# A change to a kernel

A Trainium2 kernel in Tile for eight cores. Each change is traced through the code before it is run; then its result is given, and at the end why.

## The inputs

From the reference program:

~~~python
kernel_name = 'mk_cond_resid_d2_seqx_r2_06663a'
~~~

The reference program's inputs, by name, type and shape, before any split over the cores:

~~~text
x: bfloat16 [32, 128, 512]
cond_2048: bfloat16 [32, 1024]
L0_cond_q_weight: bfloat16 [512, 512]
L0_cond_k_weight: bfloat16 [512, 512]
L0_cond_v_weight: bfloat16 [512, 512]
L0_cond_w_weight: bfloat16 [512, 512]
L0_cond_u_weight: bfloat16 [512, 512]
L1_cond_W_in: bfloat16 [2048, 512]
L1_cond_W_conv: bfloat16 [1024, 1, 4]
L1_cond_b_conv: bfloat16 [1024]
L1_cond_ln_g: bfloat16 [1024]
L1_cond_ln_b: bfloat16 [1024]
L1_cond_W_xproj: bfloat16 [48, 1024]
L1_cond_W_dt: bfloat16 [16, 16]
L1_cond_b_dt: bfloat16 [16]
L1_cond_A_log: bfloat16 [16]
L1_cond_D: bfloat16 [1024]
L1_cond_W_out: bfloat16 [512, 1024]
~~~

## The kernel

This version passes the check below.

~~~python
from concourse import mybir, bass
from concourse.dve_ops import TENSOR_ADD_SAT
dt = mybir.dt
ALU = mybir.AluOpType
AF = mybir.ActivationFunctionType
AX = mybir.AxisListType
BF, F32, F16, I32 = dt.bfloat16, dt.float32, dt.float16, dt.int32
ET = mybir.EngineType
P = 128
B = 4
T = 128
NTOK = B * T
CH = 16
NCH = T // CH
TL = 32
NM = T // TL
NT = TL * B
def input_shard_spec():
    d8 = ("core_a", "core_b", "hbm")
    return {"x": (d8, None, None), "cond_2048": (d8, None)}
def kernel(tc, ins, outs):
    nc = tc.nc
    out = outs[0]
    sb_cm = tc.sbuf_pool(name="sb", bufs=1)
    ps_cm = tc.psum_pool(name="ps", bufs=1)
    with sb_cm as sb, ps_cm as ps, nc.allow_low_precision(reason="0/1 masks, max rounded to bf16"):
        cur = [sb]
        def S(shape, d, name, tag=None, bufs=1):
            return cur[0].tile(shape, d, name=name, tag=tag or name, bufs=bufs)
        cnt = [0]
        ROT = ["mm", "w", "mm", "y", "mm", "w", "mm", "y"]
        NB = {"mm": 4, "w": 2, "y": 2}
        def PS(shape, d=F32, tag=None):
            if tag is None:
                tag = ROT[cnt[0] % 8]
                cnt[0] += 1
            return ps.tile(shape, d, name="ps_" + tag, tag=tag, bufs=NB[tag])
        mm = nc.tensor.matmul
        V, G, A = nc.vector, nc.gpsimd, nc.scalar
        ms = tc.manual_schedule(engines={ET.PE, ET.Activation, ET.DVE, ET.Pool})
        ms.__enter__()
        A.preload_act_table_set("natural_log_exp_and_others")
        cnd = S([P, 1024], BF, "cnd")
        WT = {"w": S([P, 4, 512], BF, "WTw")}
        WinT = S([P, 4, 2048], BF, "WinT")
        WxT = S([P, 8, 48], BF, "WxT")
        WoT = S([P, 8, 512], BF, "WoT")
        vecr = S([P, P], BF, "vecr")
        wxdt = S([16, 1024], BF, "wxdt")
        wcn = S([8, 512], BF, "wcn")
        outT = S([P, 4, T, B], BF, "outT")
        tu2 = S([P, 4, T, B], BF, "tu2")
        V.memset(vecr[:], 0.0)
        l0 = tc.sbuf_pool(name="l0", bufs=1)
        lp = l0.__enter__()
        x_sb = lp.tile([P, B, 512], BF, name="x_sb")
        cn4 = lp.tile([B, 1024], BF, name="cn4")
        nc.sync.dma_start(out=cn4[:], in_=ins["cond_2048"][:, :])
        nc.sync.dma_start(out=x_sb[:], in_=ins["x"].rearrange("b t h -> t b h"))
        for k in ("q", "k", "v", "u", "w"):
            if k != "w":
                WT[k] = lp.tile([P, 4, 512], BF, name="WT" + k)
            nc.sync.dma_start_transpose(out=WT[k][:], in_=ins[f"L0_cond_{k}_weight"][:, :])
        for i, k in enumerate(("ln_g", "ln_b", "D", "b_conv")):
            nc.sync.dma_start(out=vecr[8 * i:8 * i + 8, :], in_=ins["L1_cond_" + k].rearrange("(j p) -> j p", p=P))
        nc.sync.dma_start(out=vecr[32:33, 0:16], in_=ins["L1_cond_A_log"].rearrange("(a d) -> a d", a=1))
        nc.sync.dma_start(out=vecr[33:34, 0:16], in_=ins["L1_cond_b_dt"].rearrange("(a d) -> a d", a=1))
        nc.sync.dma_start(out=vecr[64:80, 0:16], in_=ins["L1_cond_W_dt"][:, :])
        nc.sync.dma_start(out=wxdt[:], in_=ins["L1_cond_W_xproj"][32:48, :])
        nc.sync.dma_start(out=wcn[:], in_=ins["L1_cond_W_conv"].rearrange("(j p) o k -> j (p o k)", p=P))
        nc.sync.dma_start_transpose(out=WinT[:], in_=ins["L1_cond_W_in"][:, :])
        nc.sync.dma_start_transpose(out=WxT[:], in_=ins["L1_cond_W_xproj"][:, :])
        nc.sync.dma_start_transpose(out=WoT[:], in_=ins["L1_cond_W_out"][:, :])
        onesf = S([P, P], F32, "onesf")
        V.memset(onesf[:], 1.0)
        V.memset(cnd[:], 0.0)
        identf = S([P, P], F32, "identf")
        G.affine_select(out=identf[:], in_=onesf[:], pattern=[[-1, P]], base=0, channel_multiplier=1,
                        compare_op=ALU.is_equal, fill=0.0)
        ident = S([P, P], BF, "ident")
        V.tensor_copy(ident[:], identf[:])
        V.tensor_copy(cnd[0:B, :], cn4[:])
        onesm = S([P, P], BF, "onesm")
        V.memset(onesm[:], 1.0 / 1024)
        m8 = S([P, 2, 4], BF, "m8")
        tmask = S([P, CH], F32, "tmask")
        pair = S([P, 2, 64], F32, "pair")
        selc = S([P, 4], BF, "selc")
        sel = S([P, 4, P], BF, "sel")
        rep = S([16, 8, 16], BF, "rep")
        m32 = S([P, 32], F32, "m32")
        one1 = S([1, 1], F32, "one1")
        V.memset(one1[:], 1.0)
        bias2 = S([P, 1024], BF, "bias2")
        G.memset(bias2[:], 0.0)
        hot = S([P, B], BF, "hot")
        phalf = S([P, 2], F32, "phalf")
        V.memset(phalf[:], 0.5)
        negm = []
        for b in range(B):
            n = S([P, 4, 32], BF, f"negm{b}")
            V.memset(n[:], 0.0)
            negm.append(n)
        V.tensor_reduce(selc[:], identf[:].rearrange("p (j r) -> p r j", j=4)[:, 0:4, :], axis=AX.X, op=ALU.add)
        V.tensor_reduce(m8[:], identf[:].rearrange("p (b h d) -> p h b d", b=4, h=2), axis=AX.X, op=ALU.add)
        V.tensor_reduce(tmask[:], identf[:].rearrange("p (h t b) -> p t h b", h=2, b=4), axis=AX.XY, op=ALU.add)
        for h in range(2):
            V.tensor_reduce(pair[:, h, :], identf[:].rearrange("p (h n) -> p n h", h=2), axis=AX.X, op=ALU.add)
        V.tensor_reduce(m32[:], identf[:].rearrange("p (b n) -> p n b", b=4), axis=AX.X, op=ALU.add)
        G.tensor_copy(sel[:], selc[:].unsqueeze(2).to_broadcast([P, 4, P]))
        V.tensor_tensor(hot[:], ident[:, 0:B], ident[:, 4:5].to_broadcast([P, B]), op=ALU.add)
        G.tensor_copy(rep[:], ident[0:16, 0:16].unsqueeze(1).to_broadcast([16, 8, 16]))
        cur[0] = lp
        xn0T = S([P, 4, B, T], BF, "xn0T")
        xT = S([P, 4, T, B], BF, "xT")
        mv0 = S([P, B, 2], F32, "mv0")
        sq = {}
        pcT = PS([P, 8, B])
        for j in range(8):
            mm(pcT[:, j, :], cnd[:, 128 * j:128 * j + 128], ident[:, 0:B], start=True, stop=True)
        s2 = S([P, 8, B], BF, "s2")
        A.activation(s2[:], pcT[:], AF.Square)
        cTa = sb.tile([P, 8, B], F32, name="cTa")
        A.copy(cTa[:], pcT[:])
        xs = []
        cbs = []
        for b in range(B):
            pc = PS([P, 512])
            mm(pc[:], ident[:, b:b + 1].to_broadcast([P, P]), cnd[:, 0:512], start=True, stop=True)
            cb = S([P, 512], BF, "cb", bufs=4)
            A.copy(cb[:], pc[:])
            cbs.append(cb)
        st0 = []
        for b in range(B):
            x_ = S([P, 512], BF, f"xs{b}")
            (V if b < 2 else G).tensor_tensor(x_[:], x_sb[:, b, :], cbs[b][:], op=ALU.mult)
            xs.append(x_)
            st0.append(S([P, 6], F32, "st0", bufs=4))
            if b > 0:
                V.bn_stats(st0[b - 1][:], xs[b - 1][:])
        V.bn_stats(st0[3][:], xs[3][:])
        for b in range(B):
            V.bn_aggr(mv0[:, b, :], st0[b][:])
        ve0 = S([P, B], F32, "ve0")
        V.tensor_scalar_add(ve0[:], mv0[:, :, 1], 1e-5)
        def square(k, e):
            g_ = k in ("u", "w")
            sq[k] = S([P, 4, 512], BF, "sq" + k, tag="sqg" if g_ else "sqw", bufs=2 if g_ else 3)
            if e is A:
                A.activation(sq[k][:], WT[k][:], AF.Square)
            else:
                e.tensor_tensor(sq[k][:], WT[k][:], WT[k][:], op=ALU.mult)
        for b in range(B):
            pt = PS([P, 4, P], BF)
            for j in range(4):
                nc.tensor.transpose(pt[:, j, :], x_sb[:, b, 128 * j:128 * j + 128], ident[:])
            A.copy(xT[:, :, :, b], pt[:])
        ln0 = S([P, B], F32, "ln0")
        A.activation(ln0[:], ve0[:], AF.Ln)
        rs0 = S([P, B], F32, "rs0")
        A.activation(rs0[:], ln0[:], AF.Exp, scale=-0.5)
        def warm(n, cols=512):
            p = PS([P, 512])
            for _ in range(n):
                mm(p[:, 0:cols], ident[:], cnd[:, 0:cols], start=True, stop=True)
        warm(8)
        xn0s = []
        for b in range(B):
            xn0 = S([P, 512], BF, "xn0", bufs=4)
            V.tensor_scalar(xn0[:], xs[b][:], mv0[:, b, 0:1], rs0[:, b:b + 1], op0=ALU.subtract, op1=ALU.mult)
            xn0s.append(xn0)
        for b in range(B):
            pt = PS([P, 4, P], BF)
            for j in range(4):
                nc.tensor.transpose(pt[:, j, :], xn0s[b][:, 128 * j:128 * j + 128], ident[:])
            if b % 2 == 1:
                A.copy(xn0T[:, :, b, :], pt[:])
            else:
                V.tensor_copy(xn0T[:, :, b, :], pt[:])
        square("q", V)
        square("k", V)
        square("v", A)
        square("u", G)
        square("w", G)
        dcs = {}
        def dcoef_mm(ks):
            pd = PS([P, len(ks), 4, B])
            for i, k in enumerate(ks):
                o0 = 0 if k in ("q", "k", "v") else 4
                for ob in range(4):
                    for j in range(4):
                        mm(pd[:, i, ob, :], sq[k][:, j, 128 * ob:128 * ob + 128], s2[:, o0 + j, :], start=(j == 0), stop=(j == 3))
            return pd
        def dcoef_ev(ks, nm, pd):
            n = len(ks)
            de = S([P, n, 4, B], F32, "de" + nm)
            V.tensor_scalar_add(de[:], pd[:], 1e-8)
            dl = S([P, n, 4, B], F32, "dl" + nm)
            A.activation(dl[:], de[:], AF.Ln)
            dd = sb.tile([P, n, 4, B], F32, name="dd" + nm)
            A.activation(dd[:], dl[:], AF.Exp, scale=-0.5)
            for i, k in enumerate(ks):
                dcs[k] = dd[:, i]
        qT = S([P, 4, B, T], BF, "qT")
        kT = S([P, 4, B, T], BF, "kT")
        vsT = S([P, 4, T, B], BF, "vsT")
        vaug = S([P, B, 16, 33], BF, "vaug")
        G.memset(vaug[:, :, :, 32:33], 1.0)
        dqk = S([P, 4, B], F32, "dqk")
        sv = S([P, 4, B], F32, "sv")
        def proj(k, ob):
            p = PS([P, B, T])
            for j in range(4):
                mm(p[:], WT[k][:, j, 128 * ob:128 * ob + 128], xn0T[:, j, :, :], start=(j == 0), stop=(j == 3))
            return p
        def lprep():
            cur[0] = sb
            pv = PS([P, P], BF)
            nc.tensor.transpose(pv[:], vecr[:], ident[:])
            vecb = S([P, 80], BF, "vecb")
            A.copy(vecb[:], pv[:, 0:80])
            pwc = PS([P, 4, 8], BF)
            for k in range(4):
                nc.tensor.transpose(pwc[:, k, :], wcn[:, :].rearrange("j (p k) -> j k p", k=4)[:, k, :], ident[0:8, 0:8])
            wconv = S([P, 4, 8], BF, "wconv")
            A.copy(wconv[:], pwc[:])
            pab = PS([P, 2])
            mm(pab[:], rep[:].rearrange("p a b -> p (a b)"), vecb[0:16, 32:34], start=True, stop=True)
            ab = S([P, 2], F32, "ab")
            A.copy(ab[:], pab[:])
            dcv = S([P, 8, 4, P], BF, "dcv")
            for j in range(8):
                G.tensor_tensor(dcv[:, j, :, :], ident[:].unsqueeze(1).to_broadcast([P, 4, P]),
                                wconv[:, :, j].unsqueeze(2).to_broadcast([P, 4, P]), op=ALU.mult)
            dgm = S([P, 8, P], BF, "dgm")
            G.tensor_tensor(dgm[:], ident[:].unsqueeze(1).to_broadcast([P, 8, P]),
                            vecb[:, 0:8].unsqueeze(2).to_broadcast([P, 8, P]), op=ALU.mult)
            cur[0] = lp
            return vecb, wconv, ab, dcv, dgm
        def bprep():
            swt = S([P, 8], F32, "swt")
            V.tensor_reduce(swt[:], wconv[:].rearrange("p k j -> p j k"), axis=AX.X, op=ALU.add)
            bt2 = S([P, 8, 5], BF, "bt2")
            V.tensor_tensor(bt2[:, :, 0:4], cTa[:], swt[:].unsqueeze(2).to_broadcast([P, 8, B]), op=ALU.mult)
            V.tensor_copy(bt2[:, :, 4], vecb[:, 24:32])
            return bt2
        def bprep2():
            pb2 = PS([P, 1024], BF)
            for j in range(8):
                nc.tensor.transpose(pb2[0:5, 128 * j:128 * j + 128], bt2[:, j, :], ident[:])
            A.copy(bias2[0:5, :], pb2[0:5, :])
        for ob in range(4):
            pk_ = proj("k", ob)
            pq_ = proj("q", ob)
            if ob == 0:
                pd = dcoef_mm(("q", "k"))
                dcoef_ev(("q", "k"), "qk", pd)
                V.scalar_tensor_tensor(dqk[:], dcs["q"], 32.0 ** -0.5, dcs["k"], op0=ALU.mult, op1=ALU.mult)
            if ob == 2:
                pd = dcoef_mm(("v",))
                dcoef_ev(("v",), "v", pd)
                V.tensor_tensor(sv[:], dcs["v"], cTa[:, 4:8, :], op=ALU.mult)
            A.copy(kT[:, ob, :, :], pk_[:])
            V.tensor_tensor(qT[:, ob, :, :], pq_[:], dqk[:, ob, :].unsqueeze(2).to_broadcast([P, B, T]), op=ALU.mult)
            if ob == 1:
                vecb, wconv, ab, dcv, dgm = lprep()
                bt2 = bprep()
            if ob == 2:
                dcoef_ev(("u", "w"), "uw", dcoef_mm(("u", "w")))
        def smax(b):
            ps4 = [PS([P, 4, P]) for _ in range(4)]
            for i in range(4):
                for j in range(4):
                    r = slice(32 * j, 32 * j + 32)
                    mm(ps4[j][:, i, :], qT[r, i, b, :], kT[r, i, b, :], start=True, stop=True)
            return ps4
        def smred(b, ps4, js=range(4)):
            for j in js:
                V.tensor_reduce(negm[b][:, j, 0:4], ps4[j][:], axis=AX.X, op=ALU.max, negate=True)
        nmTs = {}
        def nmt(b):
            pn = PS([P, P], BF)
            nc.tensor.transpose(pn[:], negm[b][:].rearrange("p j r -> p (j r)"), ident[:])
            nmT = S([P, P], BF, "nmT", bufs=2)
            V.tensor_copy(nmT[:], pn[:])
            nmTs[b] = nmT
        def vproj(ob):
            p = proj("v", ob)
            for b in range(B):
                A.activation(vsT[:, ob, :, b], p[:, b, :], AF.Copy, scale=sv[:, ob, b:b + 1])
        smred(0, smax(0))
        vproj(0)
        vproj(1)
        smred(1, smax(1))
        vproj(2)
        nmt(0)
        sm2 = smax(2)
        vproj(3)
        smred(2, sm2, (0, 1))
        nmt(1)
        smred(2, sm2, (2, 3))
        cur[0] = sb
        bbc = S([P, 512], BF, "bbc")
        dbc = S([P, 512], BF, "dbc")
        for tl, k in ((bbc, "ln_b"), (dbc, "D")):
            for h in range(2):
                nc.sync.dma_start(out=tl[64 * h:64 * h + 64, :],
                                  in_=ins["L1_cond_" + k].rearrange("(h f) -> h f", h=2)[h:h + 1, :].to_broadcast([64, 512]))
        wr = S([P, 8, 3, 16], BF, "wr")
        wg = S([P, 8, 3, 16], BF, "wg")
        wg4 = S([P, 8, 3, P], BF, "wg4")
        def wprep():
            pw = PS([P, 8, 16])
            for j in range(8):
                mm(pw[:, j, :], wxdt[:, 128 * j:128 * j + 128], vecb[0:16, 64:80], start=True, stop=True)
            G.tensor_copy(wr[:, :, 0:2, :].rearrange("p a q d -> p a (q d)"), WxT[:, :, 0:32])
            A.copy(wr[:, :, 2, :], pw[:])
            G.tensor_tensor(wg[:].rearrange("p a q d -> p a (q d)"), wr[:].rearrange("p a q d -> p a (q d)"),
                            vecb[:, 0:8].unsqueeze(2).to_broadcast([P, 8, 48]), op=ALU.mult)
            G.tensor_copy(wg4[:].rearrange("p a q (r d) -> p (a q) r d", d=16),
                          wg[:].rearrange("p a q d -> p (a q) d").unsqueeze(2).to_broadcast([P, 24, 8, 16]))
        cst = S([P, 4], F32, "cst")
        acol = S([P, 1], F32, "acol")
        def cprep():
            pk = PS([P, 3, 32])
            for j in range(8):
                mm(pk[:].rearrange("p q (h d) -> p q h d", h=2), vecb[:, 8 + j:9 + j].to_broadcast([P, P]), wr[:, j, :, :].unsqueeze(2).to_broadcast([P, 3, 2, 16]), start=(j == 0), stop=(j == 7))
            pkm = S([P, 3, 32], F32, "pkm")
            V.tensor_tensor(pkm[:], pk[:], m32[:].unsqueeze(1).to_broadcast([P, 3, 32]), op=ALU.mult)
            V.tensor_reduce(cst[:, 0:3], pkm[:], axis=AX.X, op=ALU.add)
            V.tensor_tensor(cst[:, 3:4], cst[:, 2:3], ab[:, 1:2], op=ALU.add)
        wprep()
        cur[0] = lp
        def vtr(b):
            pt = PS([P, 16, 32], BF)
            for ob in range(4):
                nc.tensor.transpose(pt[:, 4 * ob:4 * ob + 4, :].rearrange("p a d -> p (a d)"), vsT[:, ob, :, b], ident[:])
            V.tensor_copy(vaug[:, b, :, 0:32], pt[:])
        def upart(ob):
            p = PS([P, T, B])
            for j in range(4):
                mm(p[:], WT["u"][:, j, 128 * ob:128 * ob + 128], vsT[:, j, :, :], start=(j == 0), stop=(j == 3))
            tv = S([P, T, B], BF, "tv", bufs=2)
            V.tensor_tensor(tv[:], p[:], dcs["u"][:, ob, :].unsqueeze(1).to_broadcast([P, T, B]), op=ALU.mult)
            G.tensor_tensor(tu2[:, ob, :, :], tv[:], xT[:, ob, :, :], op=ALU.add)
        def attn(b):
            nmT = nmTs[b]
            ps4 = [PS([P, 4, P]) for _ in range(4)]
            for i in range(4):
                for j in range(4):
                    r = slice(32 * j, 32 * j + 32)
                    mm(ps4[j][:, i, :], sel[r, i, :], nmT[r, :], start=True, stop=False)
                for j in range(4):
                    r = slice(32 * j, 32 * j + 32)
                    mm(ps4[j][:, i, :], kT[r, i, b, :], qT[r, i, b, :], start=False, stop=True)
            pts = []
            for j in range(4):
                pT = S([P, 4, P], BF, "pT", bufs=8)
                A.activation(pT[:], ps4[j][:], AF.Exp)
                pts.append(pT)
            return pts
        aos = {}
        def av(b, pts):
            pos = [PS([P, 8, 33]), PS([P, 8, 33])]
            for j in range(4):
                for i in range(4):
                    h = 4 * i + j
                    mm(pos[h // 8][:, h % 8, :], pts[j][:, i, :], vaug[:, b, h, :], start=True, stop=True)
            ao = S([P, 16, 32], BF, "ao", bufs=2)
            rd = S([P, 16], F32, "rd", bufs=2)
            for hh in range(2):
                V.reciprocal(rd[:, 8 * hh:8 * hh + 8], pos[hh][:, :, 32])
            for hh in range(2):
                V.tensor_tensor(ao[:, 8 * hh:8 * hh + 8, :], pos[hh][:, :, 0:32],
                                rd[:, 8 * hh:8 * hh + 8].unsqueeze(2).to_broadcast([P, 8, 32]), op=ALU.mult)
            aos[b] = ao
        def aot(b):
            ao = aos[b]
            pt = PS([P, 4, P], BF)
            for ob in range(4):
                nc.tensor.transpose(pt[:, ob, :], ao[:, 4 * ob:4 * ob + 4, :].rearrange("p a d -> p (a d)"), ident[:])
            A.copy(outT[:, :, :, b], pt[:])
        pts = {0: attn(0)}
        upart(0)
        pts[1] = attn(1)
        vtr(0)
        vtr(1)
        nmt(2)
        smred(3, smax(3))
        av(0, pts[0])
        upart(1)
        pts[2] = attn(2)
        nmt(3)
        av(1, pts[1])
        aot(0)
        vtr(2)
        vtr(3)
        upart(2)
        pts[3] = attn(3)
        av(2, pts[2])
        aot(1)
        aot(2)
        av(3, pts[3])
        upart(3)
        aot(3)
        A.preload_act_table_set("silu_and_others")
        bprep2()
        cur[0] = sb
        cprep()
        cur[0] = lp
        dcw = dcs["w"]
        l0.__exit__(None, None, None)
        l1 = tc.sbuf_pool(name="l1", bufs=1, reuse_waits="tile")
        cur[0] = l1.__enter__()
        A.activation(acol[:], ab[:, 0:1], AF.Tanh)
        G.tensor_scalar_mul(acol[:], acol[:], -0.01)
        x1T = S([P, 4, T, B], BF, "x1T")
        xr = S([P, 8, 3 + T, B], BF, "xr")
        for t in range(3):
            A.mul(xr[:, :, t, :], cTa[:], -1.0)
        zer = S([P, TL], F32, "zer")
        G.memset(zer[:], 0.0)
        Pc = S([P, T], F32, "Pc")
        bnd = S([P, 2, T], F32, "bnd")
        xcs = {}
        data = {}
        def rsq(e, v, y, t):
            e.tensor_scalar(y.bitcast(I32), v.bitcast(I32), -0.5, 1597463007.0, op0=ALU.mult, op1=ALU.add)
            yield
            for _ in range(2):
                if e is V:
                    V.scalar_tensor_tensor(t, y, -0.5, y, op0=ALU.mult, op1=ALU.mult)
                    yield
                    V.tensor_tensor(t, t, v, op=ALU.mult)
                    yield
                    V.scalar_tensor_tensor(y, t, 1.5, y, op0=ALU.add, op1=ALU.mult)
                    yield
                else:
                    e.tensor_tensor(t, y, y, op=ALU.mult)
                    e.tensor_tensor(t, t, v, op=ALU.mult)
                    e.tensor_scalar(t, t, -0.5, 1.5, op0=ALU.mult, op1=ALU.add)
                    e.tensor_tensor(y, y, t, op=ALU.mult)
        def front_a(m, split=False):
            E1 = V if m == 0 else G
            ts = slice(TL * m, TL * m + TL)
            p = PS([P, 4, TL, B], tag="mm")
            n = 0
            for ob in range(4):
                for j in range(4):
                    mm(p[:, ob, :, :], WT["w"][:, j, 128 * ob:128 * ob + 128], outT[:, j, ts, :], start=(j == 0), stop=(j == 3))
                    n += 1
                    if n % 6 == 0:
                        yield 600
            yield 400
            if m == 0:
                warm(6)
            tw = S([P, 4, TL, B], BF, "tw", bufs=1)
            V.tensor_tensor(tw[:], p[:], dcw.unsqueeze(2).to_broadcast([P, 4, TL, B]), op=ALU.mult)
            E1.tensor_tensor(x1T[:, :, ts, :], tw[:], tu2[:, :, ts, :], op=ALU.add)
            yield 3
            for gq in range(2):
                p = PS([P, 4, TL, B], tag="mm")
                n = 0
                for jj in range(4):
                    j = 4 * gq + jj
                    for i in range(4):
                        mm(p[:, jj, :, :], WinT[:, i, 128 * j:128 * j + 128], x1T[:, i, ts, :], start=(i == 0), stop=(i == 3))
                    n += 4
                    if jj in (0, 2):
                        yield 400 * (1 + jj // 2)
                if split:
                    yield 0
                A.copy(xr[:, 4 * gq:4 * gq + 4, 3 + TL * m:3 + TL * m + TL, :], p[:])
                yield 400
            yield 1
            xc = S([P, 8, TL, B], BF, "xc", bufs=2)
            xcs[m] = xc
            for gq in range(2):
                p = PS([P, 4, TL, B], tag="mm")
                n = 0
                for jj in range(4):
                    j = 4 * gq + jj
                    for k in range(4):
                        mm(p[:, jj, :, :], dcv[:, j, k, :], xr[:, j, TL * m + k:TL * m + k + TL, :], start=(k == 0), stop=False)
                    mm(p[:, jj, :, :], bias2[:, 128 * j:128 * j + 128], hot[:].unsqueeze(1).to_broadcast([P, TL, B]), start=False, stop=True)
                    n += 5
                    if jj in (0, 2):
                        yield 500 * (1 + jj // 2)
                if split:
                    yield 0
                A.activation(xc[:, 4 * gq:4 * gq + 4, :, :], p[:], AF.Silu)
                yield 500
        def head(m, px, tb2, rs, X2, XD, ss):
            ts = slice(TL * m, TL * m + TL)
            V.scalar_tensor_tensor(X2[:, 0, :], px[0][:], rs[:, 32:33], bbc[:], op0=ALU.mult, op1=ALU.add)
            th = S([P, TL], F32, "th", bufs=2)
            A.activation(th[:], tb2[:, 2, :], AF.Tanh, bias=cst[:, 3:4])
            ad = S([P, TL], F32, "ad", bufs=2)
            V.tensor_scalar(ad[:], th[:], acol[:], 1.0, op0=ALU.mult, op1=ALU.add)
            junk = S([P, 512], BF, "junk", bufs=1)
            A.activation(junk[:], X2[:, 0, :], AF.Square, accum_out=ss[:, 0:1])
            yield 0
            V.tensor_tensor_scan(Pc[:, ts], ad[:], zer[:], 1.0, op0=ALU.mult, op1=ALU.add)
            iP = S([P, TL], F32, "iP", bufs=2)
            V.reciprocal(iP[:], Pc[:, ts])
            bdT = S([P, TL], BF, "bdT", bufs=2)
            V.scalar_tensor_tensor(bdT[:], tb2[:, 0, :], cst[:, 0:1], iP[:], op0=ALU.add, op1=ALU.mult)
            bdx = S([P, 2, 2, CH, B], BF, "bdx", bufs=2)
            nv = S([P, 2], F32, "nv", bufs=2)
            nrm = S([P, 2], F32, "nrm", bufs=2)
            cTt = S([P, TL], BF, "cTt", bufs=2)
            Cm = S([P, TL, 2, 4], BF, "Cm", bufs=2)
            data[m] = (X2, XD, bdx, Cm, nrm)
            def bd(c):
                for h in range(2):
                    V.tensor_tensor(bdx[:, c, h], bdT[:, CH * c:CH * c + CH].unsqueeze(2).to_broadcast([P, CH, B]),
                                    m8[:, h, :].unsqueeze(1).to_broadcast([P, CH, B]), op=ALU.mult)
            def norm(c):
                pss = PS([P, 1], tag="mm")
                mm(pss[:], pair[:].rearrange("p h n -> p (h n)"), ss[:, c:c + 1], start=True, stop=True)
                V.tensor_scalar_min(nv[:, c:c + 1], pss[:], 1.0)
                G.tensor_tensor(nrm[:, c:c + 1], nv[:, c:c + 1], phalf[:, c:c + 1], op=ALU.pow)
            norm(0)
            bd(0)
            yield 0
            A.mul(bnd[:, 0, ts], iP[:], 10.0)
            A.mul(bnd[:, 1, ts], iP[:], -10.0)
            yield 0
            V.scalar_tensor_tensor(cTt[:], tb2[:, 1, :], cst[:, 1:2], Pc[:, ts], op0=ALU.add, op1=ALU.mult)
            G.tensor_tensor(XD[:, 0, :], X2[:, 0, :], dbc[:], op=ALU.mult)
            G.tensor_tensor(Cm[:].rearrange("p t a b -> p t (a b)"), cTt[:].unsqueeze(2).to_broadcast([P, TL, 8]),
                            m8[:].rearrange("p a b -> p (a b)").unsqueeze(1).to_broadcast([P, TL, 8]), op=ALU.mult)
            yield 0
            bd(1)
            V.scalar_tensor_tensor(X2[:, 1, :], px[1][:], rs[:, 33:34], bbc[:], op0=ALU.mult, op1=ALU.add)
            A.activation(junk[:], X2[:, 1, :], AF.Square, accum_out=ss[:, 1:2])
            yield 0
            norm(1)
            G.tensor_tensor(XD[:, 1, :], X2[:, 1, :], dbc[:], op=ALU.mult)
        def front_b(m):
            first = m == 0
            E1 = V if first else G
            ts = slice(TL * m, TL * m + TL)
            xc = xcs[m]
            p = PS([P, TL, B], tag="mm")
            for j in range(8):
                mm(p[:], onesm[:], xc[:, j, :, :], start=(j == 0), stop=(j == 7))
            mu = S([P, NT], BF, "mu", bufs=2)
            A.copy(mu[:], p[:].rearrange("p t b -> p (t b)"))
            yield 800
            xcc = S([P, 8, TL, B], BF, "xcc", bufs=2)
            xsq = S([P, 8, TL, B], BF, "xsq", bufs=2)
            for hh in range(2):
                js = slice(4 * hh, 4 * hh + 4)
                E1.tensor_tensor(xcc[:, js].rearrange("p a t b -> p a (t b)"), xc[:, js].rearrange("p a t b -> p a (t b)"),
                                 mu[:].unsqueeze(1).to_broadcast([P, 4, NT]), op=ALU.subtract)
            yield 2
            A.activation(xsq[:, 0:4], xcc[:, 0:4], AF.Square)
            yield 1
            if first:
                V.tensor_tensor(xsq[:, 4:8], xcc[:, 4:8], xcc[:, 4:8], op=ALU.mult)
            else:
                A.activation(xsq[:, 4:8], xcc[:, 4:8], AF.Square)
            yield 1
            pT4 = PS([P, 3, TL, B], tag="mm")
            def pj(q):
                for j in range(8):
                    mm(pT4[:, q], wg4[:, j, q, :], xcc[:, j, :, :], start=(j == 0), stop=(j == 7))
            pj(0)
            yield 800
            pvr = PS([P, TL, B], tag="mm")
            for j in range(8):
                mm(pvr[:], onesm[:], xsq[:, j, :, :], start=(j == 0), stop=(j == 7))
            vv = S([P, 34], F32, "vv", bufs=2)
            rs = S([P, 34], F32, "rs", bufs=2)
            tn = S([P, 34], F32, "tn", bufs=2)
            vrow = S([1, NT], F32, "vrow", bufs=2)
            A.copy(vrow[:], pvr[0:1].rearrange("p t b -> p (t b)"))
            for b in range(B):
                r = slice(32 * b, 32 * b + 32)
                if first:
                    V.tensor_scalar_add(vv[r, 0:32], pvr[r, :, b], 1e-5)
                else:
                    A.copy(vv[r, 0:32], pvr[r, :, b])
            yield 800
            prow = PS([P, 2], tag="mm")
            for c in range(2):
                for h in range(2):
                    mm(prow[64 * h:64 * h + 64, c:c + 1], vrow[:, 64 * c:64 * c + 64], one1[:], start=True, stop=True)
            pj(1)
            if first:
                ra = rsq(V, vv[:, 0:32], rs[:, 0:32], tn[:, 0:32])
                rb = rsq(V, vv[:, 32:34], rs[:, 32:34], tn[:, 32:34])
                next(ra)
                next(ra)
                V.tensor_scalar_add(vv[:, 32:34], prow[:], 1e-5)
                for _ in rb:
                    next(ra, None)
            else:
                A.copy(vv[:, 32:34], prow[:])
                E1.tensor_scalar_add(vv[:], vv[:], 1e-5)
                for _ in rsq(E1, vv[:], rs[:], tn[:]):
                    pass
            yield 800
            pj(2)
            yield 800
            tB = S([P, 3, TL], F32, "tB", bufs=2)
            for b in range(B):
                r = slice(32 * b, 32 * b + 32)
                A.copy(tB[r, :, :], pT4[r, 0:3, :, b])
            X2 = S([P, 2, 512], BF, "X2", bufs=2)
            XD = S([P, 2, 512], BF, "XD", bufs=2)
            ss = S([P, 2], F32, "ss", bufs=2)
            px = []
            for c in range(2):
                p = PS([P, 512], tag="mm")
                px.append(p)
                for h in range(2):
                    for j in range(4):
                        mm(p[64 * h:64 * h + 64, 128 * j:128 * j + 128],
                           xcc[:, 4 * h + j, CH * c:CH * c + CH, :].rearrange("p t b -> p (t b)"), dgm[:, 4 * h + j, :], start=True, stop=True)
                if c == 0:
                    tb2 = S([P, 3, TL], F32, "tb2", bufs=2)
                    E1.tensor_tensor(tb2[:], tB[:], rs[:, 0:32].unsqueeze(1).to_broadcast([P, 3, TL]), op=ALU.mult)
                yield 800
            yield 1
            if first:
                yield from head(m, px, tb2, rs, X2, XD, ss)
                return
            for c in range(2):
                if first:
                    V.scalar_tensor_tensor(X2[:, c, :], px[c][:], rs[:, 32 + c:33 + c], bbc[:], op0=ALU.mult, op1=ALU.add)
                else:
                    xa = S([P, 512], BF, "xa", bufs=2)
                    A.activation(xa[:], px[c][:], AF.Copy, scale=rs[:, 32 + c:33 + c])
                    G.tensor_tensor(X2[:, c, :], xa[:], bbc[:], op=ALU.add)
                if c == 0:
                    th = S([P, TL], F32, "th", bufs=2)
                    A.activation(th[:], tb2[:, 2, :], AF.Tanh, bias=cst[:, 3:4])
                    ad = S([P, TL], F32, "ad", bufs=2)
                    E1.tensor_scalar(ad[:], th[:], acol[:], 1.0, op0=ALU.mult, op1=ALU.add)
                yield 0
            yield 1
            for c in range(2):
                junk = S([P, 512], BF, "junk", bufs=1)
                A.activation(junk[:], X2[:, c, :], AF.Square, accum_out=ss[:, c:c + 1])
            V.tensor_tensor_scan(Pc[:, ts], ad[:], zer[:], 1.0 if first else Pc[:, TL * m - 1:TL * m], op0=ALU.mult, op1=ALU.add)
            yield 0
            iP = S([P, TL], F32, "iP", bufs=2)
            V.reciprocal(iP[:], Pc[:, ts])
            yield 0
            A.mul(bnd[:, 0, ts], iP[:], 10.0)
            A.mul(bnd[:, 1, ts], iP[:], -10.0)
            bdT = S([P, TL], BF, "bdT", bufs=2)
            V.scalar_tensor_tensor(bdT[:], tb2[:, 0, :], cst[:, 0:1], iP[:], op0=ALU.add, op1=ALU.mult)
            bdx = S([P, 2, 2, CH, B], BF, "bdx", bufs=2)
            for h in range(2):
                E1.tensor_tensor(bdx[:, :, h, :, :], bdT[:].rearrange("p (c t) -> p c t", c=2).unsqueeze(3).to_broadcast([P, 2, CH, B]),
                                 m8[:, h, :].unsqueeze(1).unsqueeze(1).to_broadcast([P, 2, CH, B]), op=ALU.mult)
            yield 0
            pss = PS([P, 2], tag="mm")
            mm(pss[:], pair[:].rearrange("p h n -> p (h n)"), ss[:], start=True, stop=True)
            nv = S([P, 2], F32, "nv", bufs=2)
            V.tensor_scalar_min(nv[:], pss[:], 1.0)
            nrm = S([P, 2], F32, "nrm", bufs=2)
            G.tensor_tensor(nrm[:], nv[:], phalf[:], op=ALU.pow)
            yield 0
            cTt = S([P, TL], BF, "cTt", bufs=2)
            V.scalar_tensor_tensor(cTt[:], tb2[:, 1, :], cst[:, 1:2], Pc[:, ts], op0=ALU.add, op1=ALU.mult)
            Cm = S([P, TL, 2, 4], BF, "Cm", bufs=2)
            G.tensor_tensor(Cm[:].rearrange("p t a b -> p t (a b)"), cTt[:].unsqueeze(2).to_broadcast([P, TL, 8]),
                            m8[:].rearrange("p a b -> p (a b)").unsqueeze(1).to_broadcast([P, TL, 8]), op=ALU.mult)
            for c in range(2):
                G.tensor_tensor(XD[:, c, :], X2[:, c, :], dbc[:], op=ALU.mult)
            data[m] = (X2, XD, bdx, Cm, nrm)
        sgs = {}
        def gate(m):
            sg = S([P, 8, TL, B], BF, "sg", bufs=2)
            sgs[m] = sg
            ts = slice(TL * m, TL * m + TL)
            for gq in range(2):
                p = PS([P, 4, TL, B], tag="mm")
                for jj in range(4):
                    j = 4 * gq + jj
                    for i in range(4):
                        mm(p[:, jj, :, :], WinT[:, i, 1024 + 128 * j:1024 + 128 * j + 128], x1T[:, i, ts, :], start=(i == 0), stop=(i == 3))
                    yield 400
                A.activation(sg[:, 4 * gq:4 * gq + 4], p[:], AF.Silu)
        y2s = {}
        def gating(c, py, last):
            m, ci = c // 2, c % 2
            if ci == 0:
                y2s[m] = S([P, 8, TL, B], BF, "y2T", bufs=2)
            y2 = y2s[m]
            tl = slice(CH * ci, CH * ci + CH)
            if last:
                for h in range(2):
                    V.tensor_tensor(y2[:, 4 * h:4 * h + 4, tl, :], py[:, :, :, h, :], sgs[m][:, 4 * h:4 * h + 4, tl, :], op=ALU.mult)
            else:
                ys = S([P, 4, CH, 2, B], BF, "ys", bufs=2)
                A.copy(ys[:], py[:])
                for h in range(2):
                    G.tensor_tensor(y2[:, 4 * h:4 * h + 4, tl, :], ys[:, :, :, h, :], sgs[m][:, 4 * h:4 * h + 4, tl, :], op=ALU.mult)
        def gather(ob, rec, dsts, engs):
            with tc.collective(replica_groups=[list(range(8))], shared_outs=[rec[:]], sems=1) as cc:
                (rsem,) = cc.sems
                n = cc.remote_dma_broadcast_einops(rec[:], ob[:], remote_sem=rsem, repeat="R p f -> S p R f")
                cc.wait_inc(rsem, n, acquire=[rec[:]])
            for (dst, src), e in zip(dsts, engs):
                e.dma_start(out=dst, in_=src)
        def outp(m):
            ts = slice(TL * m, TL * m + TL)
            y2 = y2s[m]
            p = PS([P, 512], tag="mm")
            for j in range(4):
                mm(p[:, 128 * j:128 * j + 128], x1T[:, j, ts, :].rearrange("p t b -> p (t b)"), ident[:],
                   start=(j == 0), stop=False, skip_group_check=True)
            yield 400
            for j in range(8):
                mm(p[:], y2[:, j, :, :].rearrange("p t b -> p (t b)"), WoT[:, j, :], start=False, stop=(j == 7), skip_group_check=True)
                if j % 2 == 1:
                    yield 800
            ob = S([P, 512], BF, "ob", bufs=2)
            A.copy(ob[:], p[:])
            rec = S([P, 8, 512], BF, "rec", bufs=2)
            gather(ob, rec, [(out[b:b + 29:4, ts, :].rearrange("r t f -> t r f"), rec[b:b + 125:4]) for b in range(B)],
                   [nc.sync] * 4)
            yield 0
        def outh(c):
            m, ci = c // 2, c % 2
            ts = slice(CH * c, CH * c + CH)
            tl = slice(CH * ci, CH * ci + CH)
            y2 = y2s[m]
            p = PS([64, 512], tag="mm")
            for j in range(4):
                mm(p[:, 128 * j:128 * j + 128], x1T[:, j, ts, :].rearrange("p t b -> p (t b)"), ident[:],
                   start=(j == 0), stop=False, skip_group_check=True)
            yield 400
            for j in range(8):
                mm(p[:], y2[:, j, tl, :].rearrange("p t b -> p (t b)"), WoT[:, j, :],
                   start=False, stop=(j == 7), skip_group_check=True)
                yield 700
            ob = S([64, 512], BF, "obh", bufs=2)
            A.copy(ob[:], p[:])
            rec = S([64, 8, 512], BF, "rech", bufs=2)
            gather(ob, rec, [(out[b:b + 29:4, ts, :].rearrange("r t f -> t r f"), rec[b:b + 61:4]) for b in range(B)],
                   [nc.sync, nc.scalar if c == NCH - 1 else nc.sync] * 2)
            yield 0
        gs = {-1: S([P, 512], F16, "g", bufs=6)}
        G.memset(gs[-1][:], 0.0)
        jk = S([P, 1], F32, "jk")
        LHs, plrs, ws, pys = {}, {}, {}, {}
        LA = 6
        def lh(tt):
            c, t = tt // CH, tt % CH
            X2, XD, bdx, Cm, nrm = data[c // 2]
            if t == 0:
                plr = PS([P, P], tag="mm")
                mm(plr[:], bdx[:, c % 2].rearrange("p h t b -> p (h t b)"), ident[:], start=True, stop=True)
                pl = S([P, P], BF, "plr", bufs=2)
                A.activation(pl[:], plr[:], AF.Copy, scale=nrm[:, c % 2:c % 2 + 1])
                plrs[c] = pl
            if t % 4 == 0:
                LHs[tt // 4] = S([P, 4, P], BF, "LH", bufs=4)
            A.activation(LHs[tt // 4][:, t % 4, :], plrs[c][:], AF.Copy, scale=tmask[:, t:t + 1])
        def wmm(tt, warm=False):
            c = tt // CH
            w = PS([P, 512], tag="w")
            if warm:
                mm(w[:, 0:320], ident[:], data[c // 2][0][:, c % 2, 0:320], start=True, stop=True)
            mm(w[:], LHs[tt // 4][:, tt % 4, :], data[c // 2][0][:, c % 2, :], start=True, stop=True)
            ws[tt] = w
        def ymm(tt):
            c, t = tt // CH, tt % CH
            Cm = data[c // 2][3]
            py = pys[c]
            for q in range(4):
                mm(py[:, q, t, :, :], gs[tt][:, 128 * q:128 * q + 128],
                   Cm[:, tt % TL, :, :], start=False, stop=(t == CH - 1), skip_group_check=True)
        def pyinit(c):
            X2, XD, bdx, Cm, nrm = data[c // 2]
            py = PS([P, 4, CH, 2, B], tag="y")
            for h in range(2):
                for q in range(4):
                    mm(py[:, q, :, h, :], XD[:, c % 2, 128 * q:128 * q + 128],
                       ident[:, 64 * h:64 * h + 64].rearrange("p (t b) -> p t b", b=B),
                       start=(h == 0 and q == 0), stop=False, skip_group_check=True)
            pys[c] = py
        def chain(*gens):
            for gq in gens:
                yield from gq
        class Bg:
            def __init__(self, gen):
                self.g, self.wait, self.done, self.cost = gen, 0, False, 0
            def step(self):
                try:
                    v = next(self.g)
                    self.wait, self.cost = v % 100, v // 100
                except StopIteration:
                    self.done = True
            def drain(self):
                while not self.done:
                    self.step()
        Bg(front_a(0)).drain()
        fb, fa = Bg(front_b(0)), Bg(front_a(1, True))
        def run(g, n):
            for _ in range(n):
                g.step()
        run(fb, 1)
        run(fa, 3)
        run(fb, 4)
        run(fa, 1)
        run(fb, 6)
        run(fb, 1)
        run(fb, 1)
        run(fa, 4)
        run(fa, 3)
        run(fb, 1)
        lh(0)
        run(fa, 2)
        run(fb, 1)
        run(fa, 2)
        lh(1)
        lh(2)
        wmm(0)
        early = {0: lambda: (lh(3), run(fa, 1), run(fb, 1)), 1: lambda: (lh(4), run(fa, 2), run(fb, 1)),
                 2: lambda: (lh(5), run(fa, 2), run(fb, 1)), 3: lambda: (fa.drain(), fb.drain())}
        credit = 0
        ter = []
        idle = False
        for tt in range(T):
            m, c, t = tt // TL, tt // CH, tt % CH
            st = tt % TL
            if st == 0:
                if m > 0:
                    pri.drain()
                    ter.append(Bg(outp(m - 1)))
                pri = Bg(front_b(m + 1) if m + 1 < NM else iter(()))
                sec = Bg(chain(*([front_a(m + 2)] if m + 2 < NM else []), gate(m)))
                gated = False
            if st == TL - LA:
                pri.drain()
            if tt + LA < T and tt > 3:
                lh(tt + LA)
            if tt + 1 < T:
                wmm(tt + 1, warm=idle)
            if tt > 0:
                ymm(tt - 1)
            if t == 0:
                pyinit(c)
            w = ws[tt]
            V.tensor_copy(jk[:], w[:, 0:1])
            gs[tt] = S([P, 512], F16, "g", bufs=6)
            V.custom_op(TENSOR_ADD_SAT, out=gs[tt][:], in0=gs[tt - 1][:], in1=w[:], s0=bnd[:, 0, tt:tt + 1], s1=bnd[:, 1, tt:tt + 1])
            if st == 0 and m > 0:
                gating(c - 1, pys[c - 1], False)
            credit = min(credit + 7, 10)
            idle = True
            if tt in early:
                early[tt]()
                if tt == 3:
                    for k in range(4):
                        lh(LA + k)
                continue
            if pri.wait > 0:
                pri.wait -= 1
            elif not pri.done:
                pri.step()
                credit -= pri.cost
                idle = idle and pri.cost == 0
            if sec.wait > 0:
                sec.wait -= 1
            else:
                while credit > 0 and not sec.done and sec.wait == 0:
                    sec.step()
                    credit -= sec.cost
                    idle = False
            if st > 3:
                while credit > 0 and ter:
                    ter[0].step()
                    credit -= ter[0].cost
                    idle = False
                    if ter[0].done:
                        ter.pop(0)
            if not gated and (st == TL - 2 or (sec.done and st > CH)):
                sec.drain()
                gating(c - 1, pys[c - 1], False)
                gated = True
                if m == NM - 1:
                    ter.append(Bg(outh(NCH - 2)))
        while ter:
            ter.pop(0).drain()
        fin = Bg(outh(NCH - 1))
        fin.step()
        pw_ = PS([P, 512], tag="mm")
        for _ in range(4):
            mm(pw_[:], ident[:], data[NM - 1][0][:, 1, :], start=True, stop=True)
        ymm(T - 1)
        gating(NCH - 1, pys[NCH - 1], True)
        fin.drain()
        l1.__exit__(None, None, None)
        ms.__exit__(None, None, None)
~~~

## The check

Each version is built for the chip and then run in the instruction-level simulator with its race detector on. The run must end, and the outputs must be finite and agree with the reference within bounds. A version can fail by a data race, a semaphore race, a deadlock, NaN or inf, wrong values, a read of memory that it has not written, or a refusal by the build. The simulator fills memory that was never written with NaN and refuses most reads of bytes that still belong to an earlier tile. Tile gives a tile its slot at its first write; tiles of one tag take their slots in the order in which the code first writes them, while other ready work may be reordered; a deadlock over slots is found when the kernel is built. The race detector takes semaphore waits and drains, with what follows from them, as order. Queue order serves between TensorE's matmuls and transposes, except in the row-tile case below; on another engine it does not order a compute instruction's write after an earlier compute instruction's read, whatever the distance. It also counts as data races, when nothing orders them, two engines on one PSUM bank and 32-partition quadrant, reads included; two matmuls from different row tiles of one tiling mode into one bank and quadrant; and two Pool instructions in which different Q7 cores both read or both write the same 16 partitions, the cores being counted from each operand's start partition. A wait on an engine's compute instruction covers its earlier compute instructions. Most reads of SBUF or PSUM bytes last written under another tensor's name are refused, padding included.

## Change 1, to the kernel above

~~~diff
--- before.py
+++ after.py
@@ -267,16 +267,15 @@
                 bt2 = bprep()
             if ob == 2:
                 dcoef_ev(("u", "w"), "uw", dcoef_mm(("u", "w")))
-        def smax(b):
-            ps4 = [PS([P, 4, P]) for _ in range(4)]
+        def smax(b, jp):
+            js = (2 * jp, 2 * jp + 1)
+            pb = [PS([P, 4, P]) for _ in js]
             for i in range(4):
-                for j in range(4):
+                for p, j in zip(pb, js):
                     r = slice(32 * j, 32 * j + 32)
-                    mm(ps4[j][:, i, :], qT[r, i, b, :], kT[r, i, b, :], start=True, stop=True)
-            return ps4
-        def smred(b, ps4, js=range(4)):
-            for j in js:
-                V.tensor_reduce(negm[b][:, j, 0:4], ps4[j][:], axis=AX.X, op=ALU.max, negate=True)
+                    mm(p[:, i, :], qT[r, i, b, :], kT[r, i, b, :], start=True, stop=True)
+            for p, j in zip(pb, js):
+                V.tensor_reduce(negm[b][:, j, 0:4], p[:], axis=AX.X, op=ALU.max, negate=True)
         nmTs = {}
         def nmt(b):
             pn = PS([P, P], BF)
@@ -288,17 +287,18 @@
             p = proj("v", ob)
             for b in range(B):
                 A.activation(vsT[:, ob, :, b], p[:, b, :], AF.Copy, scale=sv[:, ob, b:b + 1])
-        smred(0, smax(0))
+        smax(0, 0)
+        smax(0, 1)
         vproj(0)
+        smax(1, 0)
         vproj(1)
-        smred(1, smax(1))
+        smax(1, 1)
         vproj(2)
         nmt(0)
-        sm2 = smax(2)
+        smax(2, 0)
         vproj(3)
-        smred(2, sm2, (0, 1))
         nmt(1)
-        smred(2, sm2, (2, 3))
+        smax(2, 1)
         cur[0] = sb
         bbc = S([P, 512], BF, "bbc")
         dbc = S([P, 512], BF, "dbc")
@@ -343,22 +343,21 @@
             tv = S([P, T, B], BF, "tv", bufs=2)
             V.tensor_tensor(tv[:], p[:], dcs["u"][:, ob, :].unsqueeze(1).to_broadcast([P, T, B]), op=ALU.mult)
             G.tensor_tensor(tu2[:, ob, :, :], tv[:], xT[:, ob, :, :], op=ALU.add)
-        def attn(b):
+        pts = {b: [None] * 4 for b in range(B)}
+        def attn(b, jp):
             nmT = nmTs[b]
-            ps4 = [PS([P, 4, P]) for _ in range(4)]
+            js = (2 * jp, 2 * jp + 1)
+            pb = [PS([P, 4, P]) for _ in js]
             for i in range(4):
-                for j in range(4):
+                for p, j in zip(pb, js):
                     r = slice(32 * j, 32 * j + 32)
-                    mm(ps4[j][:, i, :], sel[r, i, :], nmT[r, :], start=True, stop=False)
-                for j in range(4):
+                    mm(p[:, i, :], sel[r, i, :], nmT[r, :], start=True, stop=False)
+                for p, j in zip(pb, js):
                     r = slice(32 * j, 32 * j + 32)
-                    mm(ps4[j][:, i, :], kT[r, i, b, :], qT[r, i, b, :], start=False, stop=True)
-            pts = []
-            for j in range(4):
-                pT = S([P, 4, P], BF, "pT", bufs=8)
-                A.activation(pT[:], ps4[j][:], AF.Exp)
-                pts.append(pT)
-            return pts
+                    mm(p[:, i, :], kT[r, i, b, :], qT[r, i, b, :], start=False, stop=True)
+            for p, j in zip(pb, js):
+                pts[b][j] = S([P, 4, P], BF, "pT", bufs=8)
+                A.activation(pts[b][j][:], p[:], AF.Exp)
         aos = {}
         def av(b, pts):
             pos = [PS([P, 8, 33]), PS([P, 8, 33])]
@@ -380,28 +379,33 @@
             for ob in range(4):
                 nc.tensor.transpose(pt[:, ob, :], ao[:, 4 * ob:4 * ob + 4, :].rearrange("p a d -> p (a d)"), ident[:])
             A.copy(outT[:, :, :, b], pt[:])
-        pts = {0: attn(0)}
+        attn(0, 0)
+        attn(0, 1)
+        smax(3, 0)
+        vtr(0)
+        attn(1, 0)
+        smax(3, 1)
         upart(0)
-        pts[1] = attn(1)
-        vtr(0)
+        attn(1, 1)
+        nmt(2)
         vtr(1)
-        nmt(2)
-        smred(3, smax(3))
         av(0, pts[0])
+        attn(2, 0)
+        nmt(3)
         upart(1)
-        pts[2] = attn(2)
-        nmt(3)
+        attn(2, 1)
         av(1, pts[1])
         aot(0)
         vtr(2)
+        attn(3, 0)
+        upart(2)
+        attn(3, 1)
         vtr(3)
-        upart(2)
-        pts[3] = attn(3)
         av(2, pts[2])
         aot(1)
+        upart(3)
         aot(2)
         av(3, pts[3])
-        upart(3)
         aot(3)
         A.preload_act_table_set("silu_and_others")
         bprep2()
@@ -812,7 +816,6 @@
         run(fa, 1)
         run(fb, 6)
         run(fb, 1)
-        run(fb, 1)
         run(fa, 4)
         run(fa, 3)
         run(fb, 1)
~~~

### Trace

1. Hunks in order.
 - `smax(b, jp)`: takes two PSUM tiles per call instead of four, and the `negm[b][:, j, 0:4]` reductions move inside it. `smred` is gone.
 - Call list: `smax` halves are interleaved with `vproj` and `nmt`.
 - `attn(b, jp)`: two PSUM tiles per call, writing `pts[b][j]` in tag `pT` (bufs 8). `pts` is now a preset dict of lists.
 - Call list of `attn`, `upart`, `vtr`, `nmt`, `av`, `aot`: reordered.
 - Start of the scan: one `run(fb, 1)` is removed, so `front_b(0)` is one step shorter before the loop. This touches `XD`, `Cm`, `bnd`, `X2`, `nrm` and the `mm` tag.

2. `smax` banks. `[P, 4, P]` in F32 is 512 words, 2 KiB, one bank. Each of the two tiles receives only row tile j: `mm(p[:, i, :], qT[r, i, b, :], kT[r, i, b, :]`, with one `r` per `p`. The Trainium skill's PSUM page says that row tiles sharing a bank and quadrant collide; here two row tiles never share a tile. For jp=1, j is 2 and 3 and the negm columns are `[:, 2, 0:4]` and `[:, 3, 0:4]`. Both halves together fill all four j.

3. Do the `smax` halves finish before `nmt` reads `negm`? `smax(0, 0)` and `smax(0, 1)` precede `nmt(0)`; `smax(1, 1)` precedes `nmt(1)`; `smax(2, 1)` precedes `nmt(2)`; `smax(3, 1)` precedes `nmt(3)`. Each is traced earlier, so Tile records the dependency. The stray columns 4 to 31 of `negm` come from `V.memset(n[:], 0.0)`.

4. Could PSUM slots run out? A call holds two consecutive tags of `ROT`, one of them `mm` and the other `w` or `y`, and its readers (DVE reductions or Exp) are traced at its end. `upart`, `vproj` and `vtr` each hold one, and `av` holds two, read within the call. Nothing in the rearranged region stays open across a call, so no tag exceeds 4, 2 and 2 live tiles. Every release is traced before the next first write that needs it, so no cycle forms.

5. `attn` accumulation: for each i, the pair's `sel` matmuls with `start=True, stop=False`, then `kT` with `start=False, stop=True` into the same columns. The next i starts again in the same bank, clearing bits only of finished columns; their data stays. Groups of different j sit in different banks. Nothing is lost.

6. `pT` has 8 slots. attn(0) and attn(1) take all eight. `attn(2, 0)` needs two more, after `av(0, pts[0])` has read four; `attn(2, 1)` takes the other two. `attn(3, 0)` and `attn(3, 1)` follow `av(1, pts[1])`, which frees four. `pts[b]` is full at each `av`: `attn(1, 1)` precedes `av(1, ...)` and `attn(3, 1)` precedes `av(2, ...)`. No `None` is indexed.

7. Other operands of the new order. `nmT` has 2 slots: `nmt(2)` reuses that of nmT0, read by attn(0), and `nmt(3)` reuses that of nmT1, last read in `attn(1, 1)`, both earlier. `vtr(b)` precedes `av(b)` for b = 0, 1, 2, 3. `ao` has 2 slots: `aot(0)` comes before `av(2)`, `aot(1)` before `av(3)`. `tv` (2 slots) is consumed inside `upart`. All four `vproj` calls precede the first `upart`. The attention half closes.

8. Now the removed `run(fb, 1)`. Yields of `front_b(0)`: 1 after `mu`; 2 after `xcc`; 3 and 4 after the `xsq` halves; 5 `pj(0)`; 6 after `vv`; 7 `pj(1)` and rsq; 8 `pj(2)`; 9 and 10 for `px` c=0, 1; 11 `yield 1`. Then `head`: 12 after the first `Square`; 13 after `norm(0)` and `bd(0)`; 14 after the two `bnd` multiplies; 15 after `cTt`, `XD[:, 0, :]` and `Cm`; 16 after `X2[:, 1, :]`; the last step does `norm(1)` and `XD[:, 1, :]`.

9. Steps before the loop, old: 1 + 4 + 6 + 1 + 1 + 1 + 1 = 15. New: 1 + 4 + 6 + 1 + 1 + 1 = 14. So on entry to the loop, `bnd` has been written but the block containing `G.tensor_tensor(XD[:, 0, :], X2[:, 0, :], dbc[:], op=ALU.mult)` has not run.

10. Is `lh(0)` still served? It needs `data[0]`, `bdx[:, 0]` and `nrm[:, 0:1]`. The new order reaches step 13 just before it, and that step sets `data[m] = (X2, XD, bdx, Cm, nrm)` and calls `norm(0)` and `bd(0)`. Its `plr` tile needs an `mm` slot: live are `px[1]` and the unread tile of `fa`, two of four. `wmm(0)` reads `X2[:, 0, :]`, written in step 12. Both are sound.

11. Trip tt = 0. `lh` is skipped, since `tt > 3` is false. `wmm(1)` uses `LHs[0]` from `lh(1)`. Then `if t == 0: pyinit(c)` runs with c = 0: `mm(py[:, q, :, h, :], XD[:, c % 2, 128 * q:128 * q + 128], ...`, eight matmuls over all 512 columns of `XD[:, 0, :]`. `early[0]()`, whose `run(fb, 1)` performs step 15, comes only at the end of this trip. Does any earlier line write `XD`? The tile is created in `front_b` by `XD = S([P, 2, 512], BF, "XD", bufs=2)`, and its only writes for m = 0 are the two G lines in `head`. There is no memset. So these are reads of a tile that no preceding instruction has written, and which has no slot yet, since Tile grants it at the first write. A dependency tracker sees no earlier write to order the reads after; the G write becomes a later one.

12. The rest of the shift. `bnd` columns for tt=0 are from step 14. `ymm(0)` at tt = 1 reads `Cm` from step 15, done in `early[0]`. Steps 16 and the last run in `early[1]` and `early[2]`; `lh(16)` comes at tt = 10 and `pyinit(1)` at tt = 16, both later. Only `XD[:, 0, :]` in `pyinit(0)` is too early.

13. Weighing. The reshaped attention closes at every point examined. The fault in step 11 depends on trace order alone, so it holds on every schedule: `pyinit(0)` consumes `XD` before its first write, which should be met as a read of unwritten memory. The builder might instead stop at the slotless tile, or find a cycle between the read and the later write; the printed lines do not settle which form it takes. The forecast is a failure by reading memory never written.

Verdict before the run: it reads memory that it has not written, or goes out of bounds (chance of passing: 4 in 100).

### Result

The version read memory that it had not written, or went out of bounds.

~~~text
concourse.bass_interp.WorkerFailure: Worker process crashed during simulation: 1 (exit code 1), 2 (exit code 1), 3 (exit code 1), 4 (exit code 1), 5 (exit code 1), 6 (exit code 1), 7 (exit code 1), 8 (exit code 1)
Worker 1 raised RuntimeError: Attempt to read data for sbuf tensor XD_1285 (id: 151) accessed memory that's potentially conflicting with
- xn0_280 (line 29, id: 64)
(The other workers' errors are in this exception's `raised`, and on stderr.)
~~~

## Trying a fix

Steps 9 and 11 found it. XD_1285 is the `XD` that `pyinit(0)` reads unwritten; its bytes still belong to xn0_280, the earlier `xn0`. The prelude must supply the fifteenth step of `front_b(0)`; restoring it before `lh(0)` also keeps the later steps in their passing order.

~~~diff
--- before.py
+++ after.py
@@ -815,5 +815,5 @@
         run(fb, 4)
         run(fa, 1)
-        run(fb, 6)
+        run(fb, 7)
         run(fb, 1)
         run(fa, 4)
~~~

With `run(fb, 7)` the prelude again makes 15 steps, so `XD[:, 0, :]` and `Cm` are written before `pyinit(0)`, and the step order from there on equals the passing kernel's. The remaining risk is a fault in the halved `smax` and `attn` calls that the crash hid. Their PSUM pairs, eight `pT` slots and two `nmT` slots close on a recount, and the total of `PS` calls is unchanged, so a pass is likely. Chance of passing: 93 in 100.

The patched version passed the check.

The run confirms that fifteen prelude steps cure the read and that the halved `smax` and `attn` calls pass with them; the patched version was not run on a chip. It gives up the shorter prelude and adds no further order. "The prelude must supply the fifteenth step" is too strict: by the code, a step in trip 0 ahead of `pyinit(c)` would also put the write first, but that was not run.

## Why change 1 failed

The deciding rule comes from the check's text: most reads of bytes that still belong to an earlier tile are refused, as this one was. Before the change, the fifteenth `fb` step was traced before the loop, so the write preceded `pyinit(0)` and the dependency existed. The message does not name the reader; by the code, `pyinit` is the only printed reader of `XD`. On a chip too, by the code, the matmuls would feed stale bytes into `py` (not run).

The trace in hindsight. Steps 8, 9 and 11 decided it; recounted, they hold. The run of the failing version settles step 13's doubt about the form: the build found no cycle and did not refuse the tile, and the simulator stopped at the read. The attention reshaping that steps 2 to 7 closed stands in the patched version, which differs from the failing one only by `run(fb, 7)` in place of `run(fb, 6)`. The trace named no second fault, and the passing run showed none.

To carry over. When a step is removed from a hand-interleaved generator schedule, recount the yields and check that each tile's first write is still traced before its first reader outside the generator, here `XD` and `pyinit(0)`.
